# A change to a kernel

A Trainium2 kernel in raw Bass. Each change is traced through the code before it is run; then its result is given, and at the end why.

## The inputs

From the reference program:

~~~python
kernel_name = 'mk_sandwich_d1_jaxref_r4_55cc02'
~~~

The reference program's inputs, by name, type and shape:

~~~text
L0_attn_query: float32 [2, 2048, 256]
L0_attn_key_param: float32 [1, 32, 256]
L0_attn_Wq: float32 [256, 256]
L0_attn_bq: float32 [256]
L0_attn_Wk: float32 [256, 256]
L0_attn_bk: float32 [256]
L0_attn_Wv: float32 [256, 256]
L0_attn_bv: float32 [256]
L0_attn_Wo: float32 [256, 256]
L0_attn_bo: float32 [256]
L0_ffn_slot_query: float32 [1, 16, 256]
L0_ffn_d_Wq: float32 [256, 256]
L0_ffn_d_Wk: float32 [256, 256]
L0_ffn_d_Wv: float32 [256, 256]
L0_ffn_d_Wo: float32 [256, 256]
L0_ffn_d_bq: float32 [256]
L0_ffn_d_bk: float32 [256]
L0_ffn_d_bv: float32 [256]
L0_ffn_d_bo: float32 [256]
L0_ffn_c_Wq: float32 [256, 256]
L0_ffn_c_Wk: float32 [256, 256]
L0_ffn_c_Wv: float32 [256, 256]
L0_ffn_c_Wo: float32 [256, 256]
L0_ffn_c_bq: float32 [256]
L0_ffn_c_bk: float32 [256]
L0_ffn_c_bv: float32 [256]
L0_ffn_c_bo: float32 [256]
L0_ffn_e_ln_g: float32 [16, 256]
L0_ffn_e_ln_b: float32 [16, 256]
L0_ffn_e_W1: float32 [16, 256, 1024]
L0_ffn_e_b1: float32 [16, 1024]
L0_ffn_e_Wg: float32 [16, 256, 1024]
L0_ffn_e_bg: float32 [16, 1024]
L0_ffn_e_W2: float32 [16, 1024, 256]
L0_ffn_e_b2: float32 [16, 256]
~~~

## The kernel

This version passes the check below. Parts that the changes do not touch are left out, as marked.

~~~python
from contextlib import ExitStack
import concourse.bass as bass
from concourse import mybir
ALU = mybir.AluOpType
ACT = mybir.ActivationFunctionType
F32 = mybir.dt.float32
BF16 = mybir.dt.bfloat16
I32 = mybir.dt.int32
AX_X = mybir.AxisListType.X
P = 128
D = 256
C = D // P
NB, L = 2, 2048
NH, DH = 16, 16
NS = 32
NE, FF = 16, 1024
J = FF // P
TG = 4
GT = TG * P
NG = NB * L // GT
GB = L // GT
KT = L // P
HR = TG * NH
TOP = 8
EPS = 1e-5
FIXES = NS - TOP
EB = 3
SCALE = DH ** -0.5
def build(nc, A, out):
    with ExitStack() as ctx:
# ... lines 31 to 34 left out
        bank = [ctx.enter_context(nc.psum_tensor(f"bank{i}", [P, 512], F32)) for i in range(8)]
# ... lines 36 to 40 left out
        yn = work[:, 4096:8192].rearrange("p (t d) -> p t d", d=D)
# ... lines 42 to 71 left out
        ident = sb("ident", [P, P])
# ... lines 73 to 86 left out
        ABQ, ABK, ABV, DBQ, DBK, DBV, CBQ, CBK, CBV = range(9)
# ... lines 88 to 101 left out
        yT = sb("yT", [P, C, GT])
        d = sb("d", [P, TG * 512])
        above = sb("above", [P, TG * 512], BF16)
        top = sb("top", [P, HR, TOP])
# ... lines 106 to 128 left out
        pT = d[:, 1024:2048].rearrange("p (q n) -> p q n", q=2)
# ... lines 130 to 132 left out
        dWv = d[:, 0:512].rearrange("p (c n) -> p c n", c=C)
# ... lines 134 to 136 left out
        gT = yT[:, 0, :].rearrange("p (c m n) -> p c m n", c=C, m=2)
# ... lines 138 to 142 left out
        b1 = xin[:, 3, 0:P]
        bg = xin[:, 3, P:2 * P]
        bT1 = y[:, 3, :].rearrange("p (e g j) -> p e g j", g=2, j=J)
# ... lines 146 to 150 left out
        slotT = sb("slotT", [P, C, NB, NE])
        hidT = sb("hidT", [P, C, NB, NE])
        def over(at, n):
            return d[:, at:at + n]
# ... lines 155 to 161 stand in the diff
        newT = over(96, 64).rearrange("p (c b e) -> p c b e", c=C, b=NB)
        cKT = over(160, 64).rearrange("p (m b e) -> p m b e", m=2, b=NB)
        cVT = over(224, 64).rearrange("p (m b e) -> p m b e", m=2, b=NB)
        cWqT = spare[:, 0:512].rearrange("p (m c n) -> p m c n", m=2, c=C)
        cWq = spare[:, 512:1024].rearrange("p (c d) -> p c d", c=C)
        cbK = over(1024, 512).rearrange("p (m b h e) -> p m b h e", m=2, b=NB, h=8)
        cbV = over(1536, 512).rearrange("p (m b h e) -> p m b h e", m=2, b=NB, h=8)
# ... lines 169 to 182 left out
        w_in2 = sem("w_in2")
        w_in3 = sem("w_in3")
        q_in = sem("q_in")
# ... lines 186 to 190 left out
        consts = sem("consts")
        pe_part = sem("pe_part")
        dve_part = sem("dve_part")
# ... lines 194 to 219 left out
        o_sb = sem("o_sb")
# ... lines 221 to 226 left out
        s_sb = sem("s_sb")
# ... lines 228 to 230 left out
        pT_sb = sem("pT_sb")
        g_ps = sem("g_ps")
        slots = sem("slots")
# ... lines 234 to 238 left out
        turned = sem("turned")
        part = sem("part")
# ... lines 241 to 275 left out
        bT = bank[0:2]; bZ = bank[2:4]; bA = bank[4:6]
        psH = bank[6][:, 0:D]
        psO = bank[7][:, 0:D]
        N_W2, N_W3 = 7, 3
        (M_MISC, M_AQ, M_KQ, M_WZ, M_DK, M_DQ, M_V, M_WD) = range(1, 9)
        PREP = M_WD
        (D_Z, D_H, D_SLOT, D_T) = range(1, 5)
        ND = D_T
        (S_GT, S_ZM, S_H, S_SLOT, S_T) = range(1, 6)
        MS = S_T
# ... lines 286 to 305 left out
        def _(sp):
            def load(i, b):
                sp.dma_start(xin[:, :, :], xs[:, b, bass.ds(i * TG - b * KT, TG), :]).then_inc(xin_in, 16)
# ... lines 309 to 344 left out
            sp.wait_ge(z_ps, NG * TG)
# ... lines 346 to 350 left out
            sp.wait_ge(a_ps, KT)
# ... lines 352 to 355 left out
            for dst, src in ((lng, A['L0_ffn_e_ln_g']), (lnb, A['L0_ffn_e_ln_b']),
# ... lines 357 to 361 left out
                sp.dma_start(dst, src).then_inc(w_in2, 16)
            sp.dma_start(cWq, A['L0_ffn_c_Wq'].rearrange("(p c) n -> p c n", c=C)).then_inc(q_in, 16)
# ... lines 364 to 366 left out
            sp.wait_ge(a_ps, KT + 4)
            fetch(4)
            sp.wait_ge(a_ps, KT + 8)
            fetch(5)
            spill(4)
            sp.wait_ge(a_ps, KT + 12)
# ... lines 373 to 376 left out
            sp.wait_ge(a_ps, 2 * KT)
            fetch(8)
            spill(6)
            sp.wait_ge(o_ps, 2 * KT)
# ... lines 381 to 383 left out
            sp.wait_ge(x_new, NG)
# ... lines 385 to 388 left out
            sp.wait_ge(g_ps, KT // 2 + KT // 4)
            fetch(12)
            sp.wait_ge(pT_ps, KT)
            fetch(13)
            fetch(14)
            sp.wait_ge(g_ps, KT)
# ... lines 395 to 414 left out
            for j in range(2):
                sp.wait_ge(back[j], 16 * NG // 2)
            sp.wait_ge(stored[0], 16 * NG // 2)
            sp.wait_ge(stored[1], 16 * NG // 2)
        @block.gpsimd
        def _(pool):
            pool.memset(ident[:, :], 0.0).then_inc(consts, 1)
            pool.memset(mask[:, :], 1.0).then_inc(consts, 1)
            pool.memset(ones3[:, :], 1.0).then_inc(consts, 1)
            pool.memset(mhalf[:, :], -0.5).then_inc(consts, 1)
            pool.memset(tiny[:, :], -1e-30).then_inc(consts, 1)
            pool.memset(moved[:, :], 0.0).then_inc(consts, 1)
            for k in range(TOP):
                pool.memset(rk[:, k:k + 1], 1.0 / (k + 1)).then_inc(consts, 1)
            pool.memset(jmask[:, :, :], 1.0).then_inc(consts, 1)
            pool.memset(chain[:, :, 0], 0.0).then_inc(consts, 1)
            pool.memset(chain[:, :, 1:TOP], 1.0).then_inc(consts, 1)
            pool.memset(ones1, 1.0).then_inc(consts, 1)
            n = 10 + TOP
            pool.wait_ge(consts, n)
            pool.affine_select(out=ident[:, :], in_=ident[:, :], compare_op=ALU.not_equal, fill=1.0, base=0,
                               pattern=[[-1, P]], channel_multiplier=1).then_inc(consts, 1)
            pool.affine_select(out=mask[:, :], in_=mask[:, :], compare_op=ALU.is_ge, fill=0.0, base=0,
                               pattern=[[-DH, 8]], channel_multiplier=1).then_inc(consts, 1)
            pool.wait_ge(consts, n + 2)
            pool.affine_select(out=mask[:, :], in_=mask[:, :], compare_op=ALU.is_ge, fill=0.0, base=DH - 1,
                               pattern=[[DH, 8]], channel_multiplier=-1).then_inc(consts, 1)
            pool.wait_ge(consts, n + 3)
            pool.tensor_scalar(masks[:, :], mask[:, :], SCALE, None, ALU.mult).then_inc(consts, 1)
            pool.affine_select(out=jmask[:, :, :], in_=jmask[:, :, :], compare_op=ALU.is_ge, fill=0.0, base=0,
                               pattern=[[P, 2], [-NS, 8]], channel_multiplier=1).then_inc(consts, 1)
            pool.wait_ge(consts, n + 5)
            pool.affine_select(out=jmask[:, :, :], in_=jmask[:, :, :], compare_op=ALU.is_ge, fill=0.0, base=NS - 1,
                               pattern=[[-P, 2], [NS, 8]], channel_multiplier=-1).then_inc(consts, 1)
# ... lines 449 to 451 left out
            def roots(k, i):
                if k == 2 and not (isinstance(i, int) and i == 0):
                    hold(yn_ready, i * TG)
                hold(mean[k], i * TG + TG)
                pool.tensor_scalar(veps[:, k, :], mv[:, k, :, 1], EPS, None, ALU.add).then_inc(vare[k], 1)
                pool.tensor_scalar(shift[:, k, :], mv[:, k, :, 0], -1.0, None, ALU.mult).then_inc(vare[k], 1)
                pool.wait_ge(vare[k], i * 2 + 2)
                pool.tensor_tensor(rstd[:, k, :], veps[:, k, :], mhalf[:, :], ALU.pow).then_inc(root[k], 1)
                pool.wait_ge(root[k], i + 1)
                pool.tensor_tensor(shift[:, k, :], shift[:, k, :], rstd[:, k, :], ALU.mult).then_inc(rst[k], 1)
# ... lines 462 to 486 left out
            roots(0, 0)
            roots(0, 1)
            with pool.Fori(0, GB - 1) as i:
                subtract(i, 0)
                roots(0, i + 2)
                lower(i, 0)
            subtract(GB - 1, 0)
            roots(0, GB + 1)
            lower(GB - 1, 0)
            pool.wait_ge(dve_part, PREP)
            values(0)
            for i in range(GB, NG):
                g = i - GB
                subtract(i, 1)
                if g > 0:
                    roots(1, g - 1)
                if i + 2 < NG:
                    roots(0, i + 2)
                if g > 0:
                    roots(2, g - 1)
                if i < NG - 1:
                    lower(i, 1)
                values(g + 1)
            roots(1, 3)
            roots(2, 3)
            values(5)
            for g in range(GB, NG - 2):
                roots(1, g)
                values(g + 2, range(2))
                roots(2, g)
                values(g + 2, range(2, TG))
# ... lines 518 to 525 stand in the diff
                    pool.wait_ge(up_ps, it * 3 + (q - 2))
# ... lines 527 to 537 stand in the diff
            for q in range(NE % EB):
                lay_by(NE // EB, q)
            def weigh(j, q):
                for u in range(2):
                    pool.wait_ge(c_rs, j * 2 + (u + 1))
# ... lines 543 to 560 left out
            with pool.Fori(1, NG // 2) as h:
                combine(h * 2, 0)
                combine(h * 2 + 1, 1)
            pool.wait_ge(c_norm, (NG - 1) * TG)
            out_roots(NG - 1)
        @block.scalar
        def _(act):
# ... lines 568 to 577 left out
            def put_yT(i, guard=True):
# ... lines 579 to 581 left out
                for c in range(C):
                    act.activation(yT[:, c, :], bT[c][:, :], ACT.Copy, bias=1.0).then_inc(yT_sb, 1)
            def put_scores(i, b, tiles):
                for t in tiles:
                    act.wait_ge(z_ps, i * TG + (t + 1))
                    act.activation(scr[b][:, :, bass.ds(i * TG + (t - b * KT), 1), :].rearrange("p h o s -> p (h o) s"),
                                   bZ[t % 2][:, :].rearrange("p (h s) -> p h s", h=NH), ACT.Copy).then_inc(z_sb, 1)
# ... lines 589 to 599 left out
            def take_a(n):
# ... lines 601 to 603 left out
                act.activation(aT[:, n % 2, :], bA[n % 2][:, :], ACT.Relu).then_inc(a_sb, 1)
            def take_h(n):
# ... lines 606 to 608 left out
                act.activation(hoT[:, n % 2, :, :].rearrange("p m n -> p (m n)"), psH, ACT.Copy).then_inc(h_sb, 1)
            def take_o(n):
# ... lines 611 to 614 left out
                act.activation(o[:, g % 2, n % TG, :], psO, ACT.Copy).then_inc(o_sb, 1)
            def norm_o(g):
                act.wait_ge(rst[1], g + 1)
                for t in range(TG):
                    scaled(1, t, o[:, g % 2, t, :], o[:, g % 2, t, :]).then_inc(o_norm, 1)
            def second_norm(g):
                act.wait_ge(rst[2], g + 1)
                if g >= GB:
                    act.wait_ge(g_ps, 2 * (g - GB) + 2)
                for t in range(TG):
                    scaled(2, t, yn[:, (g % GB) * TG + t, :], x[:, g * TG + t, :]).then_inc(yn_ready, 1)
            def put_norm(g):
                b, at = g // GB, (g % GB) * GT
                act.wait_ge(ynT_ps, g + 1)
                for c in range(C):
                    act.activation(ynT[:, b, c, at:at + GT], bT[c][:, :], ACT.Copy, bias=1.0).then_inc(ynT_sb, 1)
            def put_slot_scores(g):
                at = (g % GB) * GT
                for m in range(2):
                    act.wait_ge(s_ps, g * 2 + (m + 1))
                    act.activation(s_all[:, m, at:at + GT], bT[m][:, :], ACT.Copy).then_inc(s_sb, 1)
# ... lines 636 to 639 left out
            def exponential_of_part(late, m):
                act.wait_ge(maxed, NMX + (13 if late else 6))
                half = slice(2 * GT, 4 * GT) if late else slice(0, 2 * GT)
                act.activation(s_all[:, m, half], s_all[:, m, half], ACT.Exp, bias=nmax[:, m:m + 1],
                               accum_out=(ssum if late else asum)[:, m:m + 1]).then_inc(exped, 1)
            def fading():
                act.wait_ge(maxed, NMX + 13)
                act.activation(fade[:, :], fade[:, :], ACT.Exp).then_inc(exped, 1)
            def put_probabilities(n):
# ... lines 649 to 655 stand in the diff
            put_yT(0, guard=False)
            norm_y(1)
            put_scores(0, 0, range(TG))
            put_yT(1)
# ... lines 660 to 740 left out
            put_norm(1)
# ... lines 742 to 744 left out
            put_slot_scores(1)
            norm_o(2)
# ... lines 747 to 759 left out
            second_norm(2)
            put_norm(2)
            norm_o(3)
            put_slot_scores(2)
            second_norm(3)
            for n in range(KT, 2 * KT + 2):
                if n < 2 * KT:
                    take_a(n)
                if KT < n <= 2 * KT:
                    take_h(n - 1)
                if n == 17:
                    put_norm(3)
                if n == 18:
                    put_slot_scores(3)
                if n in (20, 21):
                    exponential(n - 20)
                if 22 <= n < 30:
# ... lines 777 to 798 stand in the diff
                exponential_of_part(True, m)
            fading()
            for n in range(12, 16):
                put_probabilities(n)
# ... lines 803 to 811 left out
            def outs(j, q, guard=True):
                for u in range(2):
                    act.wait_ge(c_pT_ps, j * 2 + (u + 1))
                    act.activation(cpT[:, u, :], bA[u][:, :], ACT.Copy).then_inc(c_pT_sb, 1)
                for u in range(2):
# ... lines 817 to 819 left out
                    act.activation(co[:, q, 2 * u:2 * u + 2, :], bank[6 + u][:, :], ACT.Copy).then_inc(co_sb, 1)
# ... lines 821 to 829 left out
            act.activation(Wc[:, 1, :, :].rearrange("p c n -> p (c n)"), bank[2][:, :], ACT.Copy).then_inc(laid, 1)
# ... lines 831 to 846 left out
        def _(pe):
# ... lines 848 to 886 left out
            def project(n):
                pe.wait_ge(h_sb, n + 1)
                if n >= 1:
                    pe.wait_ge(o_sb, n)
                if n < KT:
                    pe.matmul(psO, ones3[:, :], ab3[:, :], start=True, stop=False)
                for m in range(2):
                    mm = pe.matmul(psO, hoT[:, n % 2, m, :], aWo[:, m, :], start=(m == 0 and n >= KT), stop=(m == 1))
# ... lines 895 to 905 left out
            def turn_norm(g):
                gb = g % GB
                pe.wait_ge(yn_ready, (g + 1) * TG)
                if g == 0:
                    pe.wait_ge(yT_sb, 2 * NG)
                else:
                    pe.wait_ge(s_sb, 2 * g)
                for t in range(TG):
                    for c in range(C):
                        mm = pe.transpose(bT[c][:, t * P:(t + 1) * P], yn[:, gb * TG + t, c::C], ident[:, :])
                mm.then_inc(ynT_ps, 1)
            def slot_scores(g):
                b, gb = g // GB, g % GB
                pe.wait_ge(ynT_sb, 2 * (g + 1))
                for m in range(2):
                    for c in range(C):
                        mm = pe.matmul(bT[m][:, :], Wd[:, c, m * P:(m + 1) * P], ynT[:, b, c, gb * GT:(gb + 1) * GT],
                                       start=(c == 0), stop=(c == C - 1))
                    mm.then_inc(s_ps, 1)
            def turn_p(n):
# ... lines 926 to 949 stand in the diff
            def to_slots(b, step):
                pe.wait_ge(dve_part, PREP + b * MS + (S_GT, S_ZM, S_H, S_SLOT)[step])
                if step == 0:
                    for m in range(2):
                        for c in range(C):
                            mm = pe.matmul(bZ[0][:, m * P:(m + 1) * P], gT[:, c, m, :], dWv[:, c, m * P:(m + 1) * P],
                                           start=(c == 0), stop=(c == C - 1))
                elif step == 1:
                    if b == 0:
                        for m in range(2):
                            mm = pe.matmul(bZ[1][:, m * NE:(m + 1) * NE], zm[:, m, :], sel[:, :], start=True, stop=True)
                    else:
                        for m in range(2):
                            mm = pe.matmul(bZ[1][:, m * NE:(m + 1) * NE], za[:, m, :], sel[:, :], start=(m == 0), stop=False)
                        for m in range(2):
                            mm = pe.matmul(bZ[1][:, m * NE:(m + 1) * NE], zm[:, m, :], sel[:, :], start=False, stop=(m == 1))
                elif step == 2:
                    for m in range(2):
                        mm = pe.matmul(bZ[0][0:NE, 0:D], hT[:, m, :], dWo[:, m, :], start=(m == 0), stop=(m == 1))
                else:
                    for c in range(C):
                        pe.transpose(bZ[1][:, c * NE:(c + 1) * NE], slot[:, c::C], ident[0:NE, 0:NE])
                        mm = pe.transpose(bZ[1][:, 32 + c * NE:32 + (c + 1) * NE], hid[:, c::C], ident[0:NE, 0:NE])
                mm.then_inc(pe_part, 1)
            pe.wait_ge(consts, 16 + TOP)
            pe.wait_ge(w_in, 16 * N_W0)
            for c in range(C):
                pe.transpose(bank[7][:, c * NS:(c + 1) * NS], kp[:, c::C], ident[0:NS, 0:NS])
                pe.transpose(bank[7][:, 64 + c * NE:64 + (c + 1) * NE], sq[:, c::C], ident[0:NE, 0:NE])
                pe.transpose(bank[7][:, 96 + c * NE:96 + (c + 1) * NE], b2[:, c::C], ident[0:NE, 0:NE])
            pe.transpose(bank[7][:, 128:146], brow, ident[0:18, 0:18]).then_inc(pe_part, 1)
            def turn_weight(w, bk):
                for m in range(2):
                    for c in range(C):
                        mm = pe.transpose(bank[bk][:, (m * 2 + c) * P:(m * 2 + c + 1) * P], w[:, c, m * P:(m + 1) * P],
                                          ident[:, :])
                mm.then_inc(pe_part, 1)
            turn_weight(aWq, 5)
            pe.wait_ge(dve_part, M_MISC)
# ... lines 989 to 994 left out
            pe.wait_ge(dve_part, M_KQ)
# ... lines 996 to 1000 left out
            pe.wait_ge(dve_part, M_WZ)
# ... lines 1002 to 1014 left out
            pe.wait_ge(dve_part, M_DQ)
# ... lines 1016 to 1025 left out
            pe.wait_ge(dve_part, PREP)
# ... lines 1027 to 1039 left out
            turn_norm(0)
            heads_of(1, range(5, TG + 2))
            slot_scores(0)
            scores_of(7, range(2, TG))
            heads_of(2, range(5))
            turn_norm(1)
            heads_of(2, range(5, TG + 2))
            slot_scores(1)
            heads_of(3)
            turn_norm(2)
            slot_scores(2)
            for n in range(KT, 2 * KT + 2):
                heads_step(n, KT, 2 * KT)
                if n == 17:
                    turn_norm(3)
                if n == 18:
                    slot_scores(3)
                if n == 22:
                    pe.wait_ge(w_in2, 16 * N_W2)
                if 22 <= n < 30:
# ... lines 1060 to 1106 stand in the diff
                return slots_of[n % R]
            def grow(e):
                q = e % 3
                pe.wait_ge(hcol_ready, e + 1)
                if e >= EB:
                    pe.wait_ge(ug_sb, e - 2)
                pair = [weights(3 * e), weights(3 * e + 1)]
                for c in range(C):
                    for k in range(4):
                        g, half = k // 2, k % 2
                        mm = pe.matmul(bank[q][32 * k:32 * k + 32, :], hcol[:, q, c, :],
# ... lines 1118 to 1120 left out
            def turn_up(e, q):
                pe.wait_ge(ug_sb, e + 1)
                for j in range(4):
                    mm = pe.transpose(bank[3 + q][:, j * P:(j + 1) * P], ugT[q][:, j * P:(j + 1) * P], ident[:, :])
# ... lines 1125 to 1172 left out
            pe.wait_ge(dve_part, CS + 1)
            fold_queries(0)
            pe.wait_ge(dve_part, CS + 2)
            fold_values(0)
            pe.wait_ge(dve_part, CS + 3)
            fold_queries(1)
            fold_values(1)
            pe.wait_ge(dve_part, CS + 4)
            def scores(j):
                b = j // GB
                for t in range(TG):
# ... lines 1184 to 1186 left out
                    ps = bank[u][:, (t % 2) * D:(t % 2 + 1) * D]
# ... lines 1188 to 1192 left out
            def outputs(j):
# ... lines 1194 to 1203 left out
                for u in range(2):
# ... lines 1205 to 1207 left out
                    for v in range(2):
                        ps = bank[6 + u][:, v * D:(v + 1) * D]
# ... lines 1210 to 1215 left out
            pe.wait_ge(dve_part, CS + 5)
            for j in range(NG):
                if j + 2 == GB:
                    pe.wait_ge(laid, 1)
                    pe.wait_ge(dve_part, CS + 6)
# ... lines 1221 to 1224 left out
        def _(v):
# ... lines 1226 to 1229 left out
            def own(ins, wait=True):
                steps[0] += 1
                ins.then_inc(prep, 1)
                if wait:
                    v.wait_ge(prep, steps[0])
# ... lines 1235 to 1253 left out
            v.wait_ge(consts, 16 + TOP)
# ... lines 1255 to 1269 left out
            v.tensor_copy(miscT[:, :], bank[7][:, 0:146]).then_inc(dve_part, 1)
            v.wait_ge(pe_part, M_AQ)
            def raised(k, dst, ps, column, finish):
                own(v.tensor_reduce(lift[:, k, :], ps.rearrange("p (m n) -> p m n", m=2), AX_X, ALU.add))
                own(v.tensor_tensor(lift[:, k, :], bcol[:, column, :], lift[:, k, :], ALU.subtract))
                own(v.tensor_scalar(lift[:, k, :], lift[:, k, :], 1.0 / D, None, ALU.mult))
                for m in range(2):
                    r_ = v.tensor_scalar(dst[:, m, :, :].rearrange("p c q -> p (c q)"), ps[:, m * 256:(m + 1) * 256],
                                         lift[:, k, m:m + 1], None, ALU.add)
                    if m == 0:
                        own(r_, wait=False)
                finish(r_)
            v.wait_ge(dve_part, M_MISC)
            raised(0, aWqT, bank[5][:, :], ABQ, lambda r_: r_.then_inc(dve_part, 1))
            v.wait_ge(dve_part, M_AQ)
            v.wait_ge(pe_part, M_KQ)
            for m in range(2):
                own(v.tensor_scalar(aKT[:, m, :], bank[4][:, m * NS:(m + 1) * NS], bcol[:, ABK, m:m + 1], None, ALU.add), wait=m == 1)
            own(spread(bdK[:, 0, :, :], aKT[:, 0, :], masks), wait=False)
            spread(bdK[:, 1, :, :], aKT[:, 1, :], masks).then_inc(dve_part, 1)
            for m in range(2):
                own(v.tensor_copy(aKT4[:, m, :].rearrange("p (j s) -> p j s", j=4),
                                  aKT[:, m, :].unsqueeze(1).broadcast_to([P, 4, NS])), wait=False)
            v.wait_ge(pe_part, M_WZ)
            own(v.tensor_copy(Wz[:, 0, :], bZ[0][:, :]), wait=False)
            v.tensor_copy(Wz[:, 1, :], bZ[1][:, :]).then_inc(dve_part, 1)
            def fold_dispatch():
                v.wait_ge(pe_part, M_DK)
                raised(1, dWkT, bank[5][:, :], DBK, lambda r_: r_.then_inc(dve_part, 1))
                v.wait_ge(pe_part, M_DQ)
                for m in range(2):
                    own(v.tensor_scalar(dQT[:, m, :], bank[4][:, 64 + m * NE:64 + (m + 1) * NE], bcol[:, DBQ, m:m + 1], None,
                                        ALU.add), wait=m == 1)
                own(spread(bdQ[:, 0, :, :], dQT[:, 0, :], masks), wait=False)
                spread(bdQ[:, 1, :, :], dQT[:, 1, :], masks).then_inc(dve_part, 1)
                v.wait_ge(pe_part, M_V)
                v.tensor_copy(vrep[:, :, :].rearrange("p h e -> p (h e)"), bank[6][:, 0:D]).then_inc(dve_part, 1)
            def keep_dispatch():
                v.wait_ge(pe_part, M_WD)
                v.tensor_copy(Wd[:, :, :].rearrange("p c n -> p (c n)"), bank[4][:, :]).then_inc(dve_part, 1)
# ... lines 1310 to 1319 left out
            def threshold(i):
# ... lines 1321 to 1329 left out
                v.tensor_reduce(tau[:, :], top[:, :, :], AX_X, ALU.max).then_inc(cum, 1)
# ... lines 1331 to 1401 left out
            def output_statistics(g):
                for t in range(TG):
                    v.wait_ge(o_sb, g * TG + (t + 1))
# ... lines 1405 to 1408 left out
            def keep_output(n):
                g, t = n // TG, n % TG
                v.wait_ge(o_ps, n + 1)
                v.tensor_tensor(o[:, g % 2, t, :], psO, abo, ALU.add).then_inc(o_sb, 1)
                v.wait_ge(o_sb, n + 1)
# ... lines 1414 to 1418 left out
            def join(g):
                v.wait_ge(o_norm, g * TG + TG)
                tiles = x[:, g * TG:(g + 1) * TG, :]
                v.tensor_tensor(tiles, tiles, o[:, g % 2, :, :], ALU.add).then_inc(x_new, 1)
                v.wait_ge(x_new, g + 1)
                if g > 0:
                    v.wait_ge(rst[2], g)
                statistics(2, g, lambda t: x[:, g * TG + t, :])
            def group_maximum(g):
                at = (g % GB) * GT
                for m in range(2):
                    v.wait_ge(s_sb, 2 * g + m + 1)
                    v.tensor_reduce(pmax[:, m, g % GB:g % GB + 1], s_all[:, m, at:at + GT], AX_X, ALU.max).then_inc(maxed, 1)
# ... lines 1432 to 1441 left out
            def late_maximum():
                v.wait_ge(maxed, NMX + 10)
                v.tensor_reduce(smax[:, :], pmax[:, :, 2:GB + 1], AX_X, ALU.max).then_inc(maxed, 1)
                v.wait_ge(maxed, NMX + 11)
                v.wait_ge(exped, 4)
                v.tensor_scalar(nmax[:, :], smax[:, :], -1.0, None, ALU.mult).then_inc(maxed, 1)
                v.tensor_tensor(fade[:, :], pmax[:, :, GB], smax[:, :], ALU.subtract).then_inc(maxed, 1)
# ... lines 1449 to 1455 stand in the diff
                v.tensor_tensor(share[:, :], fade[:, :], asum[:, :], ALU.mult).then_inc(merged, 1)
                v.wait_ge(merged, 1)
                v.tensor_tensor(ssum[:, :], ssum[:, :], share[:, :], ALU.add).then_inc(merged, 1)
                v.wait_ge(merged, 2)
                v.reciprocal(rsum[:, :], ssum[:, :]).then_inc(merged, 1)
                v.wait_ge(merged, 3)
                v.tensor_tensor(share[:, :], fade[:, :], rsum[:, :], ALU.mult).then_inc(merged, 1)
                v.wait_ge(merged, 4)
# ... lines 1464 to 1470 stand in the diff
                p0, s0 = PREP + b * ND, b * NSL
                if step == 0:
                    if b == 0:
                        v.wait_ge(exped, 2)
                        v.reciprocal(rsum[:, :], ssum[:, :]).then_inc(slots, 1)
                    else:
# ... lines 1477 to 1484 stand in the diff
                        z_ = v.scalar_tensor_tensor(out=zm[:, m, :].rearrange("p (h j) -> p h j", h=8),
                                                    in0=bZ[0][:, m * P:(m + 1) * P].rearrange("p (h j) -> p h j", h=8),
                                                    scalar=rsum[:, m:m + 1],
                                                    in1=mask[:, :].unsqueeze(2).broadcast_to([P, 8, DH]),
                                                    op0=ALU.mult, op1=ALU.mult)
                        z_.then_inc((slots, dve_part)[m], 1)
                elif step == 2:
                    v.wait_ge(pe_part, p0 + D_H)
                    for m in range(2):
                        h_ = v.tensor_scalar(hT[:, m, :], bZ[1][:, m * NE:(m + 1) * NE], bcol[:, DBV, m:m + 1], None, ALU.add)
                        h_.then_inc((slots, dve_part)[m], 1)
                elif step == 3:
                    v.wait_ge(pe_part, p0 + D_SLOT)
                    v.tensor_tensor(slot, bZ[0][0:NE, 0:D], sq[:, :], ALU.add).then_inc(slots, 1)
                    v.wait_ge(slots, s0 + 5)
                    v.bn_stats(sstats[:, :], slot).then_inc(smean, 1)
                    v.wait_ge(smean, 2 * b + 1)
                    v.bn_aggr(smv[:, :], sstats[:, :]).then_inc(smean, 1)
                    v.wait_ge(smean, 2 * b + 2)
                    v.wait_ge(srst, 2 * b + 2)
                    v.tensor_scalar(hid, slot, smv[:, 0:1], srstd[:, 0:1], ALU.subtract, ALU.mult).then_inc(slots, 1)
                    v.wait_ge(slots, s0 + 6)
                    v.tensor_tensor(hid, hid, lng, ALU.mult).then_inc(slots, 1)
                    v.wait_ge(slots, s0 + 7)
                    v.tensor_tensor(hid, hid, lnb, ALU.add).then_inc(dve_part, 1)
                else:
                    v.wait_ge(pe_part, p0 + D_T)
                    v.tensor_copy(slotT[:, :, b, :], bZ[1][:, 0:32].rearrange("p (c e) -> p c e", c=C)).then_inc(slots, 1)
                    v.tensor_copy(hidT[:, :, b, :], bZ[1][:, 32:64].rearrange("p (c e) -> p c e", c=C)).then_inc(dve_part, 1)
                    v.wait_ge(slots, s0 + NSL)
# ... lines 1515 to 1518 left out
            own(split3(ab3[:, :], bo3))
# ... lines 1520 to 1537 left out
            for i in range(GB, NG):
# ... lines 1539 to 1541 left out
                if i + 2 < NG:
                    first_statistics(i + 2)
                if i + 1 < NG:
# ... lines 1545 to 1548 left out
                if 0 < g < 3:
                    join(g - 1)
                settle(i, 1, False, last=i == NG - 1)
                if g == 3:
                    join(g - 1)
                if i + 1 < NG:
                    sort_top(i + 1, range(2, TG))
                    threshold(i + 1)
                if 1 < g < 3:
                    group_maximum(g - 2)
            output_statistics(3)
            check(1)
            group_maximum(1)
            join(3)
            group_maximum(2)
            v.wait_ge(abo_in, 16)
            for n in range(KT + 2, 2 * KT + 2):
                keep_output(n - 2)
                if n == 19:
                    group_maximum(3)
                    batch_maximum()
# ... lines 1570 to 1595 stand in the diff
                own(v.tensor_tensor(slotT[:, :, b, :], slotT[:, :, b, :], b2T, ALU.add), wait=b == NB - 1)
            def keep_down(e):
                v.wait_ge(down_ps, e + 1)
                v.tensor_copy(dn, bank[6][:, 0:D]).then_inc(dn_sb, 1)
# ... lines 1600 to 1604 left out
            def expert(h, k, first=False):
# ... lines 1606 to 1611 left out
                v.tensor_tensor(pre.rearrange("p g (a j) b -> p (g a) j b", a=2),
                                bank[3 + q][:, :].rearrange("p (j k x) -> p k j x", j=4, k=4)[:, :, :, 0:NB],
                                bT1[:, bass.ds(e, 1), :, :].rearrange("p o g (a j) -> p (o g a) j", a=2).unsqueeze(3)
                                .broadcast_to([P, 4, 4, NB]), ALU.add).then_inc(pred, 1)
                v.wait_ge(silued, e + 1)
# ... lines 1617 to 1622 stand in the diff
                    expert(h, k)
            keep_down(NE - 1)
            add_down(NE - 1)
            v.wait_ge(pe_part, CP + 2)
            for m in range(2):
                own(v.tensor_scalar(cKT[:, m, :, :], bank[0][:, m * 32:(m + 1) * 32].rearrange("p (b e) -> p b e", b=NB),
                                    bcol[:, CBK, m:m + 1], None, ALU.add), wait=m == 1)
            own(spread(cbK[:, 0, 0, :, :], cKT[:, 0, 0, :], masks), wait=False)
            spread(cbK[:, 1, 0, :, :], cKT[:, 1, 0, :], masks).then_inc(dve_part, 1)
            for m in range(2):
                own(v.tensor_scalar(cVT[:, m, :, :], bank[0][:, 64 + m * 32:64 + (m + 1) * 32].rearrange("p (b e) -> p b e", b=NB),
                                    bcol[:, CBV, m:m + 1], None, ALU.add), wait=m == 1)
            own(spread(cbV[:, 0, 0, :, :], cVT[:, 0, 0, :], mask), wait=False)
            spread(cbV[:, 1, 0, :, :], cVT[:, 1, 0, :], mask).then_inc(dve_part, 1)
            own(spread(cbK[:, 0, 1, :, :], cKT[:, 0, 1, :], masks), wait=False)
            own(spread(cbK[:, 1, 1, :, :], cKT[:, 1, 1, :], masks), wait=False)
            own(spread(cbV[:, 0, 1, :, :], cVT[:, 0, 1, :], mask), wait=False)
            spread(cbV[:, 1, 1, :, :], cVT[:, 1, 1, :], mask).then_inc(dve_part, 1)
            v.wait_ge(pe_part, CP + 3)
            v.tensor_copy(Wc[:, 0, :, :].rearrange("p c n -> p (c n)"), bank[1][:, :]).then_inc(dve_part, 1)
            def keep_values(b):
                v.wait_ge(pe_part, CP + (4, 6)[b])
                r_ = v.scalar_tensor_tensor(out=Vc[:, b, :, :], in0=cbo[:, :].unsqueeze(1).broadcast_to([P, 2, D]),
                                            scalar=1.0 / NH, in1=bank[(4, 3)[b]][:, :].rearrange("p (m n) -> p m n", m=2),
                                            op0=ALU.mult, op1=ALU.add)
                r_.then_inc(dve_part, 1)
            def soften(j, q):
                for u in range(2):
                    v.wait_ge(c_ps, j * 2 + (u + 1))
                    ps = bank[u][:, :].rearrange("p (r e) -> p r e", e=NE)
                    cm = cmax[:, u * 32:(u + 1) * 32]
                    v.tensor_reduce(cm, ps, AX_X, ALU.max).then_inc(c_max, 1)
                    v.wait_ge(c_max, j * 2 + (u + 1))
                    v.tensor_tensor(prob[:, q, 2 * u:2 * u + 2, :].rearrange("p t (h e) -> p (t h) e", e=NE), ps,
# ... lines 1657 to 1727 left out
~~~

## The check

Each version is built for the chip and then run in the instruction-level simulator with its race detector on. The run must end, and the outputs must be finite and agree with the reference within bounds. A version can fail by a data race, a semaphore race, a deadlock, NaN or inf, wrong values, a read of memory that it has not written, or a refusal by the build. The simulator fills memory that was never written with NaN and refuses most reads of bytes that still belong to an earlier tile.

## Change 1, to the kernel above

~~~diff
--- before.py
+++ after.py
@@ -155,7 +155,7 @@
         pre = over(0, 32).rearrange("p (g j b) -> p g j b", g=2, b=NB)
         gate = over(32, 32).rearrange("p (g j b) -> p g j b", g=2, b=NB)
         ug = xin[:, 0:3, :].rearrange("p q (j x) -> p q j x", x=32)
-        hcol = over(160, 192).rearrange("p (q c x) -> p q c x", q=EB, c=C)
+        hcol = top[:, :, :].rearrange("p r k -> p (r k)")[:, 0:192].rearrange("p (q c x) -> p q c x", q=EB, c=C)
         spare = above[:, :].bitcast(F32)
         ugT = (over(1024, 512), over(1536, 512), Wz[:, 0, :])
         dn = y[:, 0, :]
@@ -518,8 +518,9 @@
             roots(1, 6)
             roots(2, 6)
             roots(1, 7)
+            roots(2, 7)
+            pool.memset(hcol, 0.0).then_inc(consts, 1)
             slot_root(0)
-            roots(2, 7)
             slot_root(1)
             def lay_by(it, q, first=False):
                 if not first:
@@ -527,11 +528,10 @@
                 pool.tensor_copy(hcol[:, q, :, 0:NB], hidT[:, :, :, bass.ds(it * 3 + q, 1)].rearrange("p c b o -> p c (b o)"))\
                     .then_inc(hcol_ready, 1)
             pool.wait_ge(dve_part, PREP + 2 * MS)
-            pool.memset(hcol, 0.0).then_inc(consts, 1)
-            pool.memset(ug, 0.0).then_inc(consts, 1)
-            pool.wait_ge(consts, 18 + TOP)
+            pool.wait_ge(consts, 17 + TOP)
             for q in range(EB):
                 lay_by(0, q, first=True)
+            pool.memset(ug, 0.0).then_inc(consts, 1)
             with pool.Fori(1, NE // EB) as it:
                 for q in range(EB):
                     lay_by(it, q)
@@ -649,7 +649,7 @@
                 act.wait_ge(pT_ps, n + 1)
                 if n >= 2:
                     act.wait_ge(g_ps, n - 1)
-                act.activation(pT[:, n % 2, :], bZ[1][:, :], ACT.Copy).then_inc(pT_sb, 1)
+                act.activation(pT[:, n % 2, :], (bZ[1] if n < KT // 2 else bA[n % 2])[:, :], ACT.Copy).then_inc(pT_sb, 1)
             norm_y(0, guard=False)
             for dst, src, s in first_by_scalar[-5:]:
                 act.dma_start(dst, src).then_inc(s, 16)
@@ -777,22 +777,23 @@
                     put_probabilities(n - 22)
                 if n in (22, 26, 30):
                     norm_o(n // TG - 1)
-                if n in (24, 28, 32):
+                if n in (24, 28):
                     second_norm(n // TG - 2)
-                if n == 33:
-                    exponential_of_part(False, 0)
-                if n in (25, 29, 33):
+                if n in (25, 29):
                     put_norm(n // TG - 2)
                 if n in (26, 30):
                     put_slot_scores(n // TG - 2)
-            norm_o(7)
-            exponential_of_part(False, 1)
-            put_slot_scores(6)
+            for m in range(2):
+                exponential_of_part(False, m)
             put_probabilities(8)
             put_probabilities(9)
+            second_norm(6)
+            norm_o(7)
+            put_norm(6)
             put_probabilities(10)
+            put_slot_scores(6)
+            put_probabilities(11)
             second_norm(7)
-            put_probabilities(11)
             put_norm(7)
             put_slot_scores(7)
             for m in range(2):
@@ -926,24 +927,27 @@
                 b, k = n // (KT // 2), n % (KT // 2)
                 if n in (0, 8, 12):
                     pe.wait_ge(exped, {0: 2, 8: 4, 12: 6}[n])
-                if n >= 1:
+                if 1 <= n < 8:
                     pe.wait_ge(pT_sb, n)
+                if n >= 10:
+                    pe.wait_ge(pT_sb, n - 1)
+                ps = bZ[1] if n < 8 else bA[n % 2]
                 for u in range(2):
                     for m in range(2):
-                        mm = pe.transpose(bZ[1][:, (u * 2 + m) * P:(u * 2 + m + 1) * P],
+                        mm = pe.transpose(ps[:, (u * 2 + m) * P:(u * 2 + m + 1) * P],
                                           s_all[:, m, (2 * k + u) * P:(2 * k + u + 1) * P], ident[:, :])
                 mm.then_inc(pT_ps, 1)
             def mix_p(n):
                 pe.wait_ge(pT_sb, n + 1)
                 if n == 8:
-                    pe.wait_ge(dve_part, PREP + S_GT)
+                    pe.wait_ge(o_sb, 2 * KT)
                 if n == 12:
                     pe.wait_ge(part, 2)
                 first, end = ((0, KT) if n < 8 else (0, 8) if n < 12 else (8, KT))
                 for u in range(2):
                     kt = 2 * (n % (KT // 2)) + u
                     for c in range(C):
-                        mm = pe.matmul(bZ[0][:, c * 2 * P:(c + 1) * 2 * P], yn[:, kt, c::C],
+                        mm = pe.matmul((bZ[0] if n < 8 else bank[7])[:, c * 2 * P:(c + 1) * 2 * P], yn[:, kt, c::C],
                                        pT[:, n % 2, u * 2 * P:(u + 1) * 2 * P],
                                        start=(kt == first and c == 0), stop=(kt == end - 1 and c == C - 1))
                 mm.then_inc(g_ps, 1)
@@ -1060,47 +1064,50 @@
                     turn_p(n - 22)
                 if 22 < n <= 30:
                     mix_p(n - 23)
-                if n in (25, 29, 33):
+                if n in (25, 29):
                     turn_norm(n // TG - 2)
                 if n in (26, 30):
                     slot_scores(n // TG - 2)
-                if n >= 31:
-                    to_slots(0, n - 31)
-            slot_scores(6)
-            to_slots(0, 3)
-            pe.wait_ge(w_in2, 16 * N_W2)
-            pe.wait_ge(q_in, 16)
-            for m in range(2):
-                for c in range(C):
-                    pe.transpose(bank[6][:, (m * 2 + c) * P:(m * 2 + c + 1) * P], cWq[:, c, m * P:(m + 1) * P], ident[:, :])
-            for g, rows_ in ((0, b1), (1, bg)):
-                mm = pe.transpose(bank[7][:, g * P:(g + 1) * P], rows_, ident[:, :])
-            mm.then_inc(turned, 1)
-            pe.wait_ge(dve_part, PREP + MS)
             turn_p(8)
             turn_p(9)
             mix_p(8)
+            turn_norm(6)
             turn_p(10)
             mix_p(9)
-            turn_norm(7)
+            slot_scores(6)
             turn_p(11)
             mix_p(10)
-            slot_scores(7)
             mix_p(11)
+            to_slots(0, 0)
+            turn_norm(7)
             pe.wait_ge(part, 2)
             for m in range(2):
                 for c in range(C):
-                    mm = pe.matmul(bA[0][:, m * P:(m + 1) * P], gT[:, c, m, :], dWv[:, c, m * P:(m + 1) * P],
+                    mm = pe.matmul(psH[:, m * P:(m + 1) * P], gT[:, c, m, :], dWv[:, c, m * P:(m + 1) * P],
                                    start=(c == 0), stop=(c == C - 1))
             mm.then_inc(part_ps, 1)
+            to_slots(0, 1)
+            slot_scores(7)
+            to_slots(0, 2)
+            pe.wait_ge(q_in, 16)
+            pe.wait_ge(s_sb, 2 * NG)
+            for m in range(2):
+                for c in range(C):
+                    pe.transpose(bT[0][:, (m * 2 + c) * P:(m * 2 + c + 1) * P], cWq[:, c, m * P:(m + 1) * P], ident[:, :])
+            for g, rows_ in ((0, b1), (1, bg)):
+                mm = pe.transpose(bT[1][:, g * P:(g + 1) * P], rows_, ident[:, :])
+            mm.then_inc(turned, 1)
             turn_p(12)
-            for n in range(12, 15):
+            turn_p(13)
+            mix_p(12)
+            to_slots(0, 3)
+            for n in range(13, 15):
                 turn_p(n + 1)
                 mix_p(n)
             mix_p(15)
+            pe.wait_ge(dve_part, PREP + MS)
             for step in range(4):
                 to_slots(1, step)
-            pe.wait_ge(dve_part, PREP + 2 * MS)
             pe.wait_ge(dve_part, PREP + 2 * MS)
             def weights(n):
                 pe.wait_ge(e_in[n % R], 16 * (n // R + 1))
@@ -1449,7 +1456,7 @@
             def keep_early_sums():
                 v.wait_ge(g_ps, 12)
                 for c in range(C):
-                    v.tensor_copy(gT[:, c, :, :], bZ[0][:, c * 2 * P:(c + 1) * 2 * P].rearrange("p (m n) -> p m n", m=2))\
+                    v.tensor_copy(gT[:, c, :, :], bank[7][:, c * 2 * P:(c + 1) * 2 * P].rearrange("p (m n) -> p m n", m=2))\
                         .then_inc(part, 1)
             def merge():
                 v.wait_ge(exped, 7)
@@ -1464,7 +1471,7 @@
                 v.wait_ge(part_ps, 1)
                 for m in range(2):
                     v.scalar_tensor_tensor(out=za[:, m, :].rearrange("p (h j) -> p h j", h=8),
-                                           in0=bA[0][:, m * P:(m + 1) * P].rearrange("p (h j) -> p h j", h=8),
+                                           in0=psH[:, m * P:(m + 1) * P].rearrange("p (h j) -> p h j", h=8),
                                            scalar=share[:, m:m + 1], in1=mask[:, :].unsqueeze(2).broadcast_to([P, 8, DH]),
                                            op0=ALU.mult, op1=ALU.mult).then_inc(merged, 1)
             def to_slots(b, step):
@@ -1477,8 +1484,9 @@
                         v.sem_inc(slots, 1)
                     v.wait_ge(slots, s0 + 1)
                     v.wait_ge(g_ps, (b + 1) * (KT // 2))
-                    v.tensor_copy(gT[:, 0, :, :], bZ[0][:, 0:2 * P].rearrange("p (m n) -> p m n", m=2)).then_inc(slots, 1)
-                    v.tensor_copy(gT[:, 1, :, :], bZ[0][:, 2 * P:4 * P].rearrange("p (m n) -> p m n", m=2)).then_inc(dve_part, 1)
+                    ps = bZ[0] if b == 0 else bank[7]
+                    v.tensor_copy(gT[:, 0, :, :], ps[:, 0:2 * P].rearrange("p (m n) -> p m n", m=2)).then_inc(slots, 1)
+                    v.tensor_copy(gT[:, 1, :, :], ps[:, 2 * P:4 * P].rearrange("p (m n) -> p m n", m=2)).then_inc(dve_part, 1)
                 elif step == 1:
                     v.wait_ge(pe_part, p0 + D_Z)
                     for m in range(2):
@@ -1570,26 +1578,31 @@
                 if n == 22:
                     v.wait_ge(w_in2, 16 * N_W2)
                     own(v.tensor_tensor(sq[:, :], sq[:, :], dbo, ALU.add))
-                if n in (23, 27, 31):
+                if n in (23, 27):
                     join(n // TG - 1)
-                if n in (27, 31):
-                    group_maximum(n // TG - 2)
+                if n == 27:
+                    group_maximum(4)
                 if n == 31:
+                    group_maximum(5)
                     early_maximum()
-                if n >= 30:
-                    to_slots(0, n - 30)
+                if n == 32:
+                    join(6)
+            to_slots(0, 0)
             join(7)
             group_maximum(6)
-            to_slots(0, 4)
+            to_slots(0, 1)
+            keep_early_sums()
+            to_slots(0, 2)
+            group_maximum(7)
+            late_maximum()
+            to_slots(0, 3)
+            merge()
             v.wait_ge(turned, 1)
-            raised(2, cWqT, bank[6][:, :], CBQ, lambda r_: own(r_, wait=False))
-            v.tensor_copy(bT1.rearrange("p e g j -> p g e j"), bank[7][:, 0:2 * P].rearrange("p (g e j) -> p g e j", g=2, j=J))\
+            raised(2, cWqT, bT[0][:, :], CBQ, lambda r_: own(r_, wait=False))
+            v.tensor_copy(bT1.rearrange("p e g j -> p g e j"), bT[1][:, 0:2 * P].rearrange("p (g e j) -> p g e j", g=2, j=J))\
                 .then_inc(hbias, 1)
             v.wait_ge(hbias, 1)
-            keep_early_sums()
-            group_maximum(7)
-            late_maximum()
-            merge()
+            to_slots(0, 4)
             for step in range(5):
                 to_slots(1, step)
             for b in range(NB):
@@ -1617,6 +1630,7 @@
                 v.tensor_tensor(ug[:, q, :, 0:NB], gate[:, 0, :, :], gate[:, 1, :, :], ALU.mult).then_inc(ug_ready, 1)
                 if not first:
                     add_down(e - 1)
+            v.wait_ge(consts, 18 + TOP)
             expert(0, 0, first=True)
             with v.Fori(0, 5) as h:
                 for k in range(1, 4):
~~~

### Trace

1. Diff in order.
 - `hcol` moves from `d` 160:352 to `top` 0:192.
 - Pool: `roots(2, 7)` and `memset(hcol)` go ahead of `slot_root(0)`; the `ug` memset goes after the first `lay_by`; `consts` waits change.
 - Act: `put_probabilities` reads `bA[n % 2]` for n >= 8, and the tail is reordered.
 - PE: `turn_p`/`mix_p` use `bA`/`bank[7]`, the tail is reordered, and `psH` takes the early part.
 - Vector: `gT` and `za` sources follow; joins, maxima and `to_slots` are reordered; there is a wait on `consts` 18+TOP.

2. `hcol` in `top`. `top` holds 64*8 = 512 fp32 per partition, and 2*3*32 = 192 fit. The printed users of `top` are Vector instructions up to `threshold(7)`. Does the memset overtake them? `roots(2, 7)` holds `mean[2]` at 32, which needs the statistics of `join(7)`, behind all sorts on Vector's queue; the Trainium skill's DMA/PSUM material calls that queue strict FIFO (PSUM page, "Engine vs sequencer instructions"). Closed for the printed users. The fetch targets are left out.

3. `consts`. Memsets: 6 + TOP + 4 = 10+TOP; selects and masks: 2, 1, 2, 1, giving 16+TOP. `memset(hcol)` makes 17+TOP and `memset(ug)` 18+TOP. `lay_by(0, q)` waits for 17. Vector writes `ug` only after `v.wait_ge(consts, 18 + TOP)`, and the PE side follows `ug_ready`. `ug` is tiles 0..2 of `xin`, `b1`/`bg` tile 3: disjoint. The counts agree.

4. `bA` reuse. `turn_p(8)` writes bank 4 and `turn_p(9)` bank 5 with no `pT_sb` wait. Who last read them? `take_a(30)` and `take_a(31)`. `project(31)` earlier on PE waits `h_sb` 32, and `take_h(31)` follows `take_a(31)` on Act. Next, `turn_p(10)` waits `pT_sb` 9 (`put(8)` done), `turn_p(11)` 10, `turn_p(12)` 11, `turn_p(15)` 14. Two buffers, one wait each: ordered.

5. `bank[7]`. The previous content is `psO` of n=31, read by `keep_output(31)`, which brings `o_sb` to 32; `mix_p(8)` waits `o_sb` 2*KT = 32. Start flags: n=8 has kt 0 and c 0 with start, clearing the bank; c=1 overwrites; n=11 ends at kt 7. n=12 restarts at kt 8 after `part` 2, both copies of `keep_early_sums`, which itself waits `g_ps` 12. For b=1 Vector reads `bank[7]` at `g_ps` 16. No concurrent access remains.

6. `gT`. Vector writes b=0 sums (`dve_part` PREP+1), and PE `to_slots(0, 0)` reads them and raises `pe_part` to D_Z. `keep_early_sums` rewrites `gT` after `to_slots(0, 1)` has waited D_Z. PE reads it again into `psH` after `part` 2; the b=1 rewrite comes after `merge`, which waits `part_ps` 1. Bank 6's prior reader `take_h(31)` was waited through `h_sb` 32.

7. `bZ`. `put(7)` reads bank 3; `mix_p(7)` waits `pT_sb` 8 before `to_slots(0, 1)` writes it. Bank 2: `mix_p(7)`, `gT` copy at `g_ps` 8, PE step 0 at PREP+1, `zm` read at D_Z, PE step 2 at PREP+3, `slot` read at D_SLOT. `to_slots(0, 3)` writes bank 3 after PREP+4, past the `hT` read. Each hand-over has its wait.

8. `bT`. `turn_norm(6)` waits `s_sb` 12, `slot_scores(6)` `ynT_sb` 14, `turn_norm(7)` `s_sb` 14, `slot_scores(7)` `ynT_sb` 16, the `cWq` transposes `s_sb` 16. Vector reads both after `turned`; `grow` reuses the banks after PREP+2*MS, behind those reads.

9. Does the new order deadlock? Act: parts (maxed NMX+6, Vector n=31), `put(8)`, `put(9)` (`g_ps` 8), `second_norm(6)` (`rst[2]` 7 from `join(6)` at n=32), `norm_o(7)` (`rst[1]` 8 from n=33), `put_norm(6)`. PE: `turn_p(8)`, `turn_p(9)`, `mix_p(8)`, `turn_norm(6)`; each input exists. Then `put(10)` needs `g_ps` 9 and `pT_ps` 11; `slot_scores(6)` needs `ynT_sb` 14, already done. `put(11)` needs `g_ps` 10, from `mix_p(9)`. Vector's `join(7)` needs `o_norm` 32, then `group_maximum(6)` `s_sb` 14, which comes before `put(11)` on Act. PE `to_slots(0, 0)` needs only PREP+1, issued before `join(7)`. No cycle so far.

10. Continuing. `turn_norm(7)` needs `yn_ready` 32, through `rst[2]` 8 and `join(7)`. PE then waits `part` 2: Vector is past D_Z and `g_ps` 12. PE `to_slots(0, 1)` gives D_H; Vector gives PREP+3, then waits `s_sb` 16, from `slot_scores(7)`, issued before PE step 2. `late_maximum` waits `exped` 4 and raises maxed to NMX+13; Act gives `exped` 5, 6, 7. `turn_p(12)` goes. Vector `to_slots(0, 3)` needs `srst` 2: Pool has passed `roots(2, 7)`. `merge` has `exped` 7 and `part_ps`; `turned` comes before `turn_p(12)`. PE `to_slots(0, 3)` gives D_T for Vector's step 4. The run can proceed.

11. `yn` overwrite: `second_norm(6)` waits `g_ps` 6, past the readers of tiles 8..11; `second_norm(7)` waits 8. `pT[0]` for `put(12)` waits `g_ps` 11, past `mix_p(10)`. `s_all` 1024: for g=6 comes after PE's batch-0 transposes, by PE order and `s_ps`.

12. Softmax values. maxed: groups 4 and 5 give 4, early 2 = 6, groups 6 and 7 = 10, late 13. `rsum` of b=0 is read by `zm` before `merge` rewrites it; the late `ssum` is written after maxed+13, past the b=0 reciprocal. `slots`: 1, 2, 3, 4, 5, 6, 7, 8, so s0+5 to s0+7 match.

13. `cWq`, `b1`, `bg` are now read after `mix_p(11)`, while Sync runs `fetch(12)` from `g_ps` 12. Could it hit them? Its target is left out; no printed line puts it over `above` or `xin`. `bT1` must outlive `to_slots(1, 3)`, so writing it before step 4 of b=0 is harmless. `za` is now written while PE may read `slot`/`hid`; their placement is left out, and no printed line overlaps them.

14. Weighing: no printed access lacks an order and no wait lacks its increment. The riskiest new access is `mix_p(8)` into `bank[7]`, closed by `pe.wait_ge(o_sb, 2 * KT)`. What remains is the unprinted aliases. The forecast is a pass.

Verdict before the run: it passes the check (chance of passing: 82 in 100).

### Result

The version passed the check. It also gave the right result on a Trainium2 chip.

## Why change 1 passed

A near version failed with a data race:

~~~text
RaceCondition: Single-core race (core 0)
WRITE(yT) without proper synchronization with prior op READ(yT) which is PE instruction #679, but this WRITE is only synchronized with PE instructions through #678.
Prior Instruction I-2578 :  PE Matmult wait:S[dve_part]>=9 out=[dt.float32@bank2_set:[[512, 128], [1, 128]]] in=[dt.float32@d_set:[[2048, 128], [1, 128]], dt.float32@yT_set:[[1024, 128], [1, 128]]] start_tensor_calc=True stop_tensor_calc=False tile_size=(128, 128) tile_position=(0, 0) 
Current Instruction I-4810 : DVE TensorCopy wait:S[g_ps]>=12 out=[dt.float32@yT_set:[[1024, 128], [1, 256]]] in=[dt.float32@bank7_set:[[512, 128], [1, 256]]]  update:S[part]++1
~~~

From that version to this one:

~~~diff
--- before.py
+++ after.py
@@ -1591,6 +1591,6 @@
             join(7)
             group_maximum(6)
+            to_slots(0, 1)
             keep_early_sums()
-            to_slots(0, 1)
             to_slots(0, 2)
             group_maximum(7)
~~~

The place where it could most easily break is the second write of `gT`, which lies in `yT`. Vector fills `gT` with the batch-0 sums. PE reads it in `to_slots(0, 0)`, waiting `dve_part` at PREP+1 = 9, and `keep_early_sums()` then rewrites it from `bank[7]`.

That function waits only `g_ps` 12, the increment of `mix_p(11)`. PE issues `mix_p(11)` before `to_slots(0, 0)`, so 12 does not cover the later reads. Here Vector first runs `to_slots(0, 1)`, whose `v.wait_ge(pe_part, p0 + D_Z)` waits 8 + 1 = 9. The last step-0 matmul raises that count, so all reads of `gT` are finished.

The near version swapped the two calls. Its message names a PE Matmult with wait `dve_part`>=9, reading `yT` into `bank2`, against a DVE TensorCopy with wait `g_ps`>=12, reading `bank7` into `yT`. PE is known only through #678, while the reader is #679.

The rule comes from the message and the code: overwriting a buffer that another engine reads needs a wait on an increment at or after its last read. The following read into `psH` is held by `part` 2, and the batch-1 rewrite by `part_ps` 1 in `merge()`.

The trace in hindsight. The forecast was right. Step 6 decided it: it names `keep_early_sums` rewriting `gT` only after `to_slots(0, 1)` has waited D_Z, exactly the order that the near version lacked. The counts recheck: `consts` 16+TOP to 18+TOP, `o_sb` 32, maxed NMX+13, `slots` 1 to 8. Step 14 names `mix_p(8)` into `bank[7]` as the riskiest access; the near version's fault was in `gT`, which step 6 had closed. Steps 2 and 13 rest on left-out lines: the fetch targets and the placement of `za`, `slot` and `hid`. The pass shows that the simulator found no race there.

To carry over. When a buffer is refilled earlier in a reordered schedule, check that the writer's wait counts an increment at or after the last reader on the other engine, rather than one that only shows that the new source is ready.
